# A change to a kernel

A Trainium2 kernel in raw Bass. Each change is traced through the code before it is run; then its result is given, and at the end why.

## The inputs

From the reference program:

~~~python
kernel_name = 'mk_gps_d2_gnn_r16_7c58ec'
~~~

The reference program's inputs, by name, type and shape:

~~~text
x: float32 [6250, 256]
src: int32 [100000]
dst: int32 [100000]
edge_weight: float32 [100000]
L0_gnn_w1: float32 [256, 256]
L0_gnn_gamma1: float32 [256]
L0_gnn_beta1: float32 [256]
L0_gnn_w2: float32 [256, 256]
L0_gnn_eps_weight: float32 [1]
L0_gnn_gamma_h: float32 [256]
L0_gnn_beta_h: float32 [256]
L0_mix_Wq: float32 [4, 256, 256]
L0_mix_Wk: float32 [4, 256, 256]
L0_mix_Wv: float32 [4, 256, 256]
L0_mix_Wo: float32 [4, 256, 256]
L0_mix_bo: float32 [4, 256]
L0_mix_ln1_g: float32 [4, 256]
L0_mix_ln1_b: float32 [4, 256]
L0_mix_W1: float32 [4, 256, 1024]
L0_mix_b1: float32 [4, 1024]
L0_mix_W2: float32 [4, 1024, 256]
L0_mix_b2: float32 [4, 256]
L0_mix_ln2_g: float32 [4, 256]
L0_mix_ln2_b: float32 [4, 256]
L0_ffn_router_w: float32 [8, 256]
L0_ffn_w1: float32 [8, 256, 256]
L0_ffn_b1: float32 [8, 256]
L0_ffn_w2: float32 [8, 256, 256]
L0_ffn_b2: float32 [8, 256]
L1_gnn_W_layer: float32 [256, 256]
L1_gnn_b_layer: float32 [256]
L1_gnn_w_a1: float32 [1, 256]
L1_gnn_b_a1: float32 [1]
L1_gnn_w_a2: float32 [1, 256]
L1_gnn_b_a2: float32 [1]
L1_mix_ln1_g: float32 [256]
L1_mix_ln1_b: float32 [256]
L1_mix_Wx: float32 [256, 256]
L1_mix_bx: float32 [256]
L1_mix_Wq: float32 [32, 4]
L1_mix_Wk: float32 [32, 4]
L1_mix_Wv: float32 [32, 32]
L1_mix_Wo: float32 [256, 256]
L1_mix_bo: float32 [256]
L1_mix_ln2_g: float32 [256]
L1_mix_ln2_b: float32 [256]
L1_mix_W1: float32 [256, 1024]
L1_mix_b1: float32 [1024]
L1_mix_W2: float32 [1024, 256]
L1_mix_b2: float32 [256]
L1_ffn_attention_mask: float32 [8, 1, 1, 256]
L1_ffn_wr: float32 [256, 1]
L1_ffn_br: float32 [1]
L1_ffn_w1: float32 [256, 1024]
L1_ffn_b1: float32 [1024]
L1_ffn_w2: float32 [1024, 256]
L1_ffn_b2: float32 [256]
~~~

## The kernel

This version passes the check below. Parts that the changes do not touch are left out, as marked.

~~~python
from contextlib import ExitStack, contextmanager
import numpy as np
import concourse.bass as bass
from concourse import mybir
F32 = mybir.dt.float32
I32 = mybir.dt.int32
BF16 = mybir.dt.bfloat16
ALU = mybir.AluOpType
ACT = mybir.ActivationFunctionType
AX_X = mybir.AxisListType.X
ds = bass.ds
P = 128
N = 6250
D = 256
# ... lines 15 to 18 left out
NCH = N // CW
# ... lines 20 to 29 left out
class Phase:
# ... lines 31 to 36 left out
    def sb(self, name, shape, dt=F32):
        return self.ctx.enter_context(self.nc.sbuf_tensor(f"{self.name}_{name}", shape, dt))
    def ps(self, name, shape, dt=F32):
        return self.ctx.enter_context(self.nc.psum_tensor(f"{self.name}_{name}", shape, dt))
    def sem(self, name):
        s = self.nc.alloc_semaphore(f"{self.name}_{name}")
        self.sems.append(s)
        return s
# ... lines 45 to 114 left out
HB = NODES // P
PB = 4
NB = 110
# ... lines 118 to 122 left out
class Edges:
    def __init__(self, nc, scratch, keep, sums, orders, table_d):
        def sb(ctx, name, shape, dt=F32):
            return ctx.enter_context(nc.sbuf_tensor(f"edges_{name}", shape, dt))
        self.nc, self.orders, self.table_d = nc, orders, table_d
        self.place = [None, sb(keep, "place1", [P, ET], I32)]
        self.record = [None, sb(keep, "record1", [P, ET, 3])]
        self.acc, self.bucket = sb(sums, "acc", [P, HB, D + 1]), sb(scratch, "bucket", [1, NPR], I32)
        self.rec, self.idx = sb(scratch, "rec", [P, ST, 3]), sb(scratch, "idx", [P, ST], I32)
        self.one = [sb(scratch, f"one{b}", [P, 2 * PB, P]) for b in range(2)]
# ... lines 133 to 140 left out
        sem = lambda name: nc.alloc_semaphore(f"edges_{name}")
# ... lines 142 to 144 left out
        self.landed = [sem(f"landed{q}") for q in range(GR)]
        self.scaled, self.onehot, self.summed, self.added = (sem(n) for n in ("scaled", "onehot", "summed", "added"))
    def dve_rank(self, dve, v):
        vec, mask, run = self.nc.vector, self.mask, self.run
        def select(v):
            if v >= 3:
                dve.wait_ge(self.picked, v - 2)
            vec.tensor_scalar(mask[v % 3][:, :], self.hi[:, :], float(v), None, ALU.is_equal).then_inc(self.masked, 1)
# ... lines 153 to 156 left out
        if v < HB:
# ... lines 158 to 160 left out
            vec.tensor_tensor_scan(run[v % 2][:, :], mask[v % 3][:, :], mask[v % 3][:, :], self.base[:, v:v + 1], ALU.add, ALU.bypass).then_inc(self.scanned, 1)
        if v:
# ... lines 163 to 165 left out
            vec.copy_predicated(self.pos[:, :], mask[(v - 1) % 3][:, :].bitcast(mybir.dt.uint16), run[(v - 1) % 2][:, :]).then_inc(self.picked, 1)
    def dve_place(self, dve):
        vec, rank_i = self.nc.vector, self.place[1]
        dve.wait_ge(self.picked, HB)
        vec.tensor_scalar(rank_i[:, :], self.pos[:, :], -1.0, None, ALU.add).then_inc(self.placed, 1)
        dve.wait_ge(self.placed, 1)
        vec.tensor_scalar(self.lane_i[:, :], rank_i[:, :], P - 1, None, ALU.bitwise_and).then_inc(self.placed, 1)
        vec.tensor_scalar(self.tile_i[:, :], rank_i[:, :], 7, None, ALU.logical_shift_right).then_inc(self.placed, 1)
        dve.wait_ge(self.placed, 3)
        vec.scalar_tensor_tensor(rank_i[:, :], self.lane_i[:, :], float(ST), self.tile_i[:, :], ALU.mult, ALU.add).then_inc(self.placed, 1)
# ... lines 176 to 203 left out
    def pool_prepare(self, pool):
# ... lines 205 to 211 left out
        nc.gpsimd.tensor_copy(self.idx[:, :], self.rec[:, :, 1]).then_inc(self.ready, 1)
        pool.wait_ge(self.ready, GR + 1)
    def pool_gather(self, pool, n):
        if n >= GR:
            pool.wait_ge(self.summed, (n - GR + 1) * PB)
        for j in range(2 * PB):
            t = n * 2 * PB + j
            self.nc.gpsimd.indirect_dma_start(self.g[n % GR][:, j, 0:D], None, self.table_d, bass.IndirectOffsetOnAxis(self.idx[:, t:t + 1], 0)).then_inc(
                self.landed[n % GR], 16)
    def dve_select(self, dve, n):
        if n == 0:
            dve.wait_ge(self.ready, GR + 1)
        if n >= 2:
            dve.wait_ge(self.summed, (n - 1) * PB)
        T8 = 2 * PB
        self.nc.vector.tensor_tensor(self.one[n % 2][:, :, :], self.iota_t[:, None, :].to_broadcast([P, T8, P]),
                                     self.rec[:, n * T8:(n + 1) * T8, 0:1].to_broadcast([P, T8, P]), ALU.is_equal).then_inc(self.onehot, 1)
    def dve_add(self, dve, u, s_ps):
        h = dve.value_load(self.bucket[0:1, u:u + 1], min_val=0, max_val=HB - 1)
        dve.wait_ge(self.summed, u + 1)
        if u:
            dve.wait_ge(self.added, u)
        self.nc.vector.tensor_tensor(self.acc[:, ds(h, 1), :], self.acc[:, ds(h, 1), :], s_ps[u % 2][:, None, 0:D + 1], ALU.add).then_inc(self.added, 1)
    def act_scale(self, act, n):
        if n == 0:
            act.wait_ge(self.ready, GR + 1)
        act.wait_ge(self.landed[n % GR], (n // GR + 1) * (32 * PB))
# ... lines 239 to 242 left out
    def pe_sum(self, pe, u, s_ps):
        n, k = u // PB, u % PB
        if k == 0:
            pe.wait_ge(self.onehot, n + 1)
            pe.wait_ge(self.scaled, n + 1)
        if u >= 2:
            pe.wait_ge(self.added, u - 1)
        for t in range(2):
            mm = self.nc.tensor.matmul(s_ps[u % 2][:, 0:D + 1], self.one[n % 2][:, 2 * k + t, :], self.g[n % GR][:, 2 * k + t, :], start=(t == 0), stop=(t == 1))
        mm.then_inc(self.summed, 1)
def open_stage(nc, name, x_d, table_d, keys, weights, orders, edges, c_d):
    S = range(2)
    with Phase(nc, name) as ph:
# ... lines 256 to 262 left out
        ident, eps_t = ph.sb("ident", [P, P]), ph.sb("eps", [P, 1])
# ... lines 264 to 281 left out
        split, counted, summed, laid = ([ph.sem(f"{n}{s}") for s in S] for n in ("split", "counted", "summed", "laid"))
        masked, scanned, picked, placed, signed = ph.sem("masked"), ph.sem("scanned"), ph.sem("picked"), ph.sem("placed"), ph.sem("signed")
# ... lines 284 to 287 left out
        def _(sp):
# ... lines 289 to 297 left out
            for c in range(NCH):
# ... lines 299 to 306 left out
                sp.dma_start(rows_of(table_d, c), row[c % 3][:, :, :]).then_inc(row_saved[c % 3], 16)
            for s in S:
                sp.wait_ge(laid[s], 10)
                sp.dma_start(orders[s][1].rearrange("(p j) -> p j", j=PB), bucket_i[s][0:NB, :]).then_inc(saved, 16)
# ... lines 311 to 315 left out
        def _(dve):
# ... lines 317 to 362 left out
            def counts(s):
                dve.wait_ge(signed, HB * (s + 1))
# ... lines 365 to 368 left out
            def lay_out(s):
                dve.wait_ge(summed[s], 1)
# ... lines 371 to 386 left out
                nc.vector.tensor_tensor(passed[s][:, :, :], cum[s][:, None, :].to_broadcast([P, PB, HB]),
                                        number[:, :].unsqueeze(2).to_broadcast([P, PB, HB]), ALU.is_le).then_inc(laid[s], 1)
                dve.wait_ge(laid[s], 7)
                nc.vector.tensor_reduce(in_bucket[s][:, :], passed[s][:, :, :], AX_X, ALU.add).then_inc(laid[s], 1)
# ... lines 391 to 428 left out
        def _(act):
            def root(c):
# ... lines 431 to 435 left out
                nc.scalar.activation(rstd[c % 2][:, :], dev[c % 2][:, :], ACT.Exp, scale=-0.5).then_inc(inverted, 1)
            def compare(s, v):
                n = HB * s + v
                if n >= 2:
                    act.wait_ge(signed, n - 1)
                nc.scalar.activation(signs[n % 2][:, :], hi[s][:, :], ACT.Sign, bias=half[:, v:v + 1], accum_out=above[s][:, v:v + 1]).then_inc(signed, 1)
# ... lines 442 to 455 left out
        def _(pe):
            pe.wait_ge(ident_in, 16)
            def total(s):
# ... lines 459 to 462 left out
                nc.tensor.matmul(sums[s][:, 64:64 + HB], ones[:, :], count[s][:, :], start=True, stop=True).then_inc(summed[s], 1)
# ... lines 464 to 477 left out
        def _(pool):
            nc.gpsimd.memset(edges.acc[:, :, :], 0.0).then_inc(cleared, 1)
# ... lines 480 to 491 left out
class RowNorm:
    def __init__(self, nc, ph, x, ident, turned_ps, gain, offset, eps=1e-5, by_exp=False, depth=2, read=None):
        self.depth, self.read = depth, read
        self.nc, self.x, self.ident, self.ps, self.gain, self.offset, self.by_exp, self.eps = nc, x, ident, turned_ps, gain, offset, by_exp, eps
# ... lines 496 to 516 left out
    def act_root(self, act, n, b):
# ... lines 518 to 525 left out
        self.nc.scalar.activation(self.rstd[b][:, :], self.dev[b][:, :], ACT.Exp, scale=-0.5).then_inc(self.inverted, 1)
    def dve_norm(self, dve, n, b):
# ... lines 528 to 533 left out
        if self.read is not None:
            dve.wait_ge(self.read, n + START - self.depth + 1)
# ... lines 536 to 555 left out
def attend_rows(nc, name, span, edges, first, x_d, qT_d, mixer, c_d, gain_d, offset_d, wq_d, wk_d, wv_d, wo_d, bo_d):
    KH, KP, R, scale = 2, P, 32, 32 ** -0.25
    NQ = D // R
    with SpanPhase(nc, name, span) as ph:
        x = [ph.sb(f"x{b}", [TT, 2, D]) for b in range(2)]
        ident, blocks, eighth, bo, diag = ph.sb("ident", [P, P]), ph.sb("blocks", [KP, KH, P]), ph.sb("eighth", [P, P]), ph.sb("bo", [P, 2]), ph.sb("diag", [P, 2, P])
# ... lines 562 to 565 left out
        kmax, run, nbias, fade, ksum = ([ph.sb(f"{n}{b}", [KP, KH]) for b in range(2)] for n in ("kmax", "run", "nbias", "fade", "ksum"))
# ... lines 567 to 573 left out
        s_ps = [ph.ps(f"s_ps{k}", [P, 512]) for k in range(2)]
# ... lines 575 to 591 left out
        def _(sp):
# ... lines 593 to 597 left out
            def save(c):
                sp.wait_ge(qT_copied, c + NOW)
                sp.dma_start(qT_d[:, :, ds(c * CW, CW)], qT[c % 2][:, :, :]).then_inc(q_saved[c % 2], 16)
# ... lines 601 to 679 left out
        def _(act):
# ... lines 681 to 686 left out
            for c in range(NCH):
# ... lines 688 to 697 left out
                last.then_inc(faded, 1)
# ... lines 699 to 702 left out
                nc.scalar.activation(qe[b][:], qs[b][:], ACT.Exp, scale=scale).then_inc(q_exp, 1)
# ... lines 704 to 726 left out
        def _(dve):
# ... lines 728 to 740 left out
            def added(c, k):
# ... lines 742 to 750 left out
            for c in range(NCH):
# ... lines 752 to 754 left out
                nc.vector.tensor_reduce(kmax[b][:, :], kps, AX_X, ALU.max).then_inc(k_maxed, 1)
                dve.wait_ge(k_maxed, c + NOW)
                dve.wait_ge(k_run, c + PREV)
                dve.wait_ge(faded, c + PREV)
# ... lines 759 to 761 left out
                nc.vector.tensor_scalar(nbias[b][:, :], run[b][:, :], -scale, None, ALU.mult).then_inc(k_bias, 1)
# ... lines 763 to 765 left out
                nc.vector.tensor_reduce(qmax[b][:, :], qps, AX_X, ALU.max).then_inc(q_maxed, 1)
# ... lines 767 to 777 left out
                nc.vector.tensor_reduce(qsum[b][:, :], qe[b][:], AX_X, ALU.add).then_inc(q_summed, 1)
# ... lines 779 to 785 left out
                dve.wait_ge(faded, c + NOW)
# ... lines 787 to 803 left out
def forward_rows(nc, name, span, edges, first, rank, KH, KP, x_d, qT_d, mixer, out_d, c_d, gain_d, offset_d, w1_d, b1_d, w2_d, b2_d):
    F = 4 * D
    FG = F // P
    with (SpanPhase(nc, name, span) if span else Phase(nc, name)) as ph:
# ... lines 808 to 813 left out
        ident, ones, diag, b2row = ph.sb("ident", [P, P]), ph.sb("ones", [P, TT]), ph.sb("diag", [P, 2, P]), ph.sb("b2row", [TT, D])
# ... lines 815 to 817 left out
        s_ps = [ph.ps(f"s_ps{k}", [P, 512]) for k in range(2)]
# ... lines 819 to 830 left out
        def _(sp):
            for b in range(2):
                sp.sem_inc(saved[b], 16)
            def load(c, b):
                sp.dma_start(q[b][:, :, :], qT_d[:, :, ds(c * CW, CW)]).then_inc(loaded[b], 16)
# ... lines 836 to 915 left out
        def _(dve):
# ... lines 917 to 927 left out
            def added(c, k):
# ... lines 929 to 964 left out
def attend_low(nc, name, span, x_d, qT_d, mixer, c_d, gain_d, offset_d, wx_d, bx_d, wq_d, wk_d, wv_d, wo_d, bo_d):
    KP, R, NQ = 32, 4, 8
    with SpanPhase(nc, name, span) as ph:
        x = [ph.sb(f"x{b}", [TT, 2, D]) for b in range(3)]
        ident, blocks, eighth, diag = ph.sb("ident", [P, P]), ph.sb("blocks", [KP, D]), ph.sb("eighth", [P, KP]), ph.sb("diag", [P, 2, P])
# ... lines 970 to 975 left out
        kmax, run, nbias, fade, ksum = ([ph.sb(f"{n}{b}", [KP, 1]) for b in range(2)] for n in ("kmax", "run", "nbias", "fade", "ksum"))
# ... lines 977 to 986 left out
        (k_made, q_made, ekT_made, sum_made, qT_made, k_maxed, k_run, k_bias, q_plus, q_maxed, q_less, q_exp, q_summed, q_rec, q_normed, k_exp, faded,
         ekT_copied, qT_copied, sum_added, total_added) = (ph.loop_sem(n) for n in (
             "k_made", "q_made", "ekT_made", "sum_made", "qT_made", "k_maxed", "k_run", "k_bias", "q_plus", "q_maxed", "q_less", "q_exp", "q_summed",
             "q_rec", "q_normed", "k_exp", "faded", "ekT_copied", "qT_copied", "sum_added", "total_added"))
        started, ended, turned, scaled, fed_made, fed_plus, ctx_made, masked, ctx_turned, ctx_copied, mixed, kept = (ph.sem(n) for n in (
            "started", "ended", "turned", "scaled", "fed_made", "fed_plus", "ctx_made", "masked", "ctx_turned", "ctx_copied", "mixed", "kept"))
        ln = RowNorm(nc, ph, x, ident, turn_ps, gain, offset, by_exp=True, depth=3, read=sum_made)
# ... lines 994 to 1000 left out
        def _(sp):
# ... lines 1002 to 1008 left out
            def save(c):
                sp.wait_ge(qT_copied, c + NOW)
                sp.dma_start(qT_d[:, :, ds(c * CW, CW)], qT[c % 2][:, :, :]).then_inc(q_saved[c % 2], 16)
# ... lines 1012 to 1096 left out
        def _(act):
# ... lines 1098 to 1108 left out
            for c in range(NCH):
# ... lines 1110 to 1113 left out
                nc.scalar.activation(ek[b][:, :], kps, ACT.Exp, bias=nbias[b][:, 0:1], accum_out=ksum[b][:, 0:1]).then_inc(k_exp, 1)
                act.wait_ge(sum_added, c + OLD)
                nc.scalar.activation(fade[b][:, :], run[1 - b][:, :], ACT.Exp, bias=nbias[b][:, 0:1]).then_inc(faded, 1)
# ... lines 1117 to 1120 left out
                nc.scalar.activation(qe[b][:], qs[b][:], ACT.Exp).then_inc(q_exp, 1)
# ... lines 1122 to 1134 left out
            for k in range(2):
                last = nc.scalar.activation(means[:, k, :], k_ps[:, k * P:k * P + KP], ACT.Identity, bias=offset[:, k:k + 1], scale=gain[:, k:k + 1])
# ... lines 1137 to 1147 left out
        def _(dve):
# ... lines 1149 to 1167 left out
            def sums_added(c, b):
                dve.wait_ge(sum_made, c + NOW)
                dve.wait_ge(sum_added, c + PREV)
                nc.vector.scalar_tensor_tensor(sumt[:, :], sumt[:, :], fade[b][:, 0:1], sums, ALU.mult, ALU.add).then_inc(sum_added, 1)
            dve.wait_ge(started, 7)
            dve.wait_ge(folded, 2)
            for c in range(NCH):
# ... lines 1175 to 1177 left out
                nc.vector.tensor_reduce(kmax[b][:, :], kps, AX_X, ALU.max).then_inc(k_maxed, 1)
                dve.wait_ge(k_maxed, c + NOW)
                dve.wait_ge(k_run, c + PREV)
                dve.wait_ge(faded, c + PREV)
# ... lines 1182 to 1190 left out
                nc.vector.tensor_reduce(qmax[b][:, :], qb[b][:], AX_X, ALU.max).then_inc(q_maxed, 1)
# ... lines 1192 to 1201 left out
                nc.vector.tensor_reduce(qsum[b][:, :], qe[b][:], AX_X, ALU.add).then_inc(q_summed, 1)
# ... lines 1203 to 1205 left out
                dve.wait_ge(faded, c + NOW)
                dve.wait_ge(total_added, c + PREV)
                nc.vector.scalar_tensor_tensor(total[:, :], total[:, :], fade[b][:, 0:1], ksum[b][:, :], ALU.mult, ALU.add).then_inc(total_added, 1)
# ... lines 1209 to 1223 left out
GR = 5
EARLY_ROWS = 13
def bucket_rows(nc, sp, order, rec, bucket, loaded):
    sp.dma_start(rec[:, 0:ST, :], order[0].rearrange("(p t) c -> p t c", p=P)).then_inc(loaded, 16)
# ... lines 1228 to 1234 stand in the diff
            return ctx.enter_context(nc.sbuf_tensor(f"messages_{name}", shape, dt))
        self.nc, self.order, self.table_d = nc, order, table_d
        self.acc, self.ident, self.bucket = sb("acc", [P, HB, D + 1], ctx=held), sb("ident", [P, P], ctx=held), sb("bucket", [1, NPR], I32)
# ... lines 1238 to 1244 stand in the diff
        self.heldT = [sb(f"heldT{b}", [P, T8, P], BF16) for b in range(2)]
        self.stays, self.a1_c, self.look = sb("stays", [P, NPR]), sb("a1_c", [P, NPR]), sb("look", [P, NPR, LOOK], BF16)
# ... lines 1247 to 1266 stand in the diff
        pool.dma_start(self.bucket[0:1, :], order[1].rearrange("(o u) -> o u", o=1)).then_inc(self.loaded, 16)
        pool.wait_ge(self.loaded, 32)
        nc.gpsimd.tensor_copy(self.idx[:, :], self.rec[:, :, 1]).then_inc(self.ready, 1)
# ... lines 1270 to 1281 stand in the diff
        if n == 0:
            dve.wait_ge(self.ready, 2)
        if n >= ONES:
# ... lines 1285 to 1301 stand in the diff
        vec, b = self.nc.vector, n % 2
        now, new = slice(n * PB, (n + 1) * PB), slice(n * PB + 1, (n + 1) * PB + 1)
        dve.wait_ge(self.peaked, 2 * n + 2)
        if n:
            dve.wait_ge(self.raw, n)
        vec.tensor_tensor_scan(self.best[:, new], self.stays[:, now], self.peak[b][:, :], self.best[:, n * PB:n * PB + 1], ALU.mult, ALU.max).then_inc(self.chained, 1)
# ... lines 1308 to 1310 left out
        vec.tensor_tensor(self.mraw[b][:, :], self.best[:, new], self.a1_c[:, now], ALU.add).then_inc(self.raw, 1)
# ... lines 1312 to 1314 left out
        vec.scalar_tensor_tensor(self.m32[b][:, :], self.mraw[b][:, :], 0.01, self.mraw[b][:, :], ALU.mult, ALU.max).then_inc(self.maxed, 1)
        dve.wait_ge(self.maxed, n + 1)
        vec.tensor_copy(self.look[:, now, 3], self.m32[b][:, :]).then_inc(self.m_hi, 1)
        dve.wait_ge(self.m_hi, n + 1)
        vec.tensor_tensor(self.look[:, now, 4], self.m32[b][:, :], self.look[:, now, 3], ALU.subtract).then_inc(self.m_mid, 1)
        dve.wait_ge(self.m_mid, n + 1)
        vec.tensor_tensor(self.m[:, new], self.look[:, now, 3], self.look[:, now, 4], ALU.add).then_inc(self.m_sum, 1)
# ... lines 1322 to 1324 left out
        vec.tensor_tensor(self.drop[b][:, :], self.m[:, now], self.m[:, new], ALU.subtract).then_inc(self.dropped, 1)
    def dve_exponents(self, dve, n):
        if not 0 <= n < NB:
            return
        vec, b = self.nc.vector, n % 2
# ... lines 1330 to 1340 stand in the diff
        if n >= 2:
            dve.wait_ge(self.exped, n - 1)
        vec.tensor_tensor(self.d[b][:, :], self.lz[b][:, :], self.found[b][:, :, 1], ALU.subtract).then_inc(self.less, 1)
    def dve_weight(self, dve, n):
        if not 0 <= n < NB:
            return
        one = self.one[n % ONES]
        dve.wait_ge(self.held_s, n + 1)
        dve.wait_ge(self.exped, n + 1)
        self.nc.vector.tensor_tensor(one[:, :, :], one[:, :, :], self.ev[n % 2][:, :].unsqueeze(2).to_broadcast([P, T8, P]), ALU.mult).then_inc(self.weighted, 1)
    def dve_add(self, dve, n, k):
        if not 0 <= n < NB:
            return
        u = n * PB + k
        h = dve.value_load(self.bucket[0:1, u:u + 1], min_val=0, max_val=HB - 1)
        if k == 0:
            dve.wait_ge(self.faded, n + 1)
# ... lines 1358 to 1364 stand in the diff
            return
        act.wait_ge(self.onehot, n + 1)
        act.wait_ge(self.shifted, n + 1)
        if n:
            act.wait_ge(self.hturned, 2 * n)
        for j in range(T8):
            ins = self.nc.scalar.activation(self.held[:, j, :], self.one[n % ONES][:, j, :], ACT.Copy, scale=self.a2s[n % 2][:, j:j + 1])
        ins.then_inc(self.held_s, 1)
    def act_sign(self, act, n, k):
        if not 0 <= n < NB:
            return
# ... lines 1376 to 1382 stand in the diff
        b = n % 2
        act.wait_ge(self.dropped, n + 1)
        if n >= 2:
# ... lines 1386 to 1394 stand in the diff
        act.wait_ge(self.less, n + 1)
        if n >= 2:
            act.wait_ge(self.weighted, n - 1)
        self.nc.scalar.activation(self.ev[n % 2][:, :], self.d[n % 2][:, :], ACT.Exp).then_inc(self.exped, 1)
    def pe_turn(self, pe, n, k):
        if not 0 <= n < NB:
# ... lines 1401 to 1420 stand in the diff
            return
        u = n * PB + k
        pe.wait_ge(self.weighted, n + 1)
# ... lines 1424 to 1430 stand in the diff
        ones = ph.sb("ones", [1, P])
        a1_rows, a2_rows, a1_t = ph.sb("a1_rows", [HB, P]), ph.sb("a2_rows", [NT, TT]), ph.sb("a1_t", [P, NPR])
        bucket_row, bucket_f, is_bucket = ph.sb("bucket_row", [P, NPR], I32), ph.sb("bucket_f", [P, NPR]), ph.sb("is_bucket", [HB, NPR])
        rest, low, least, number, spare = ph.sb("rest", [P, NPR]), ph.sb("low", [NT, 1]), ph.sb("least", [1, 1]), ph.sb("number", [P, 1]), ph.sb("spare", [P, P])
        p_ps, t_ps = ph.ps("p_ps", [P, 512]), ph.ps("t_ps", [P, 512])
        loaded, edge0, pre, found0 = (ph.sem(n) for n in ("loaded", "edge0", "pre", "found0"))
        ident, iota_t, look, shift, stays = ms.ident, ms.iota_t, ms.look, ms.shift, ms.stays
# ... lines 1438 to 1440 left out
        def _(sp):
            sp.wait_ge(edge0, 1)
            for to, src in ((iota_t[:, :], c_d["iota"]), (ident[:, :], c_d["ident"]), (a1_rows[0:HB - 1, :], scores_d[1, 0:FULL].rearrange("(h l) -> h l", l=P)),
                            (a1_rows[HB - 1:HB, 0:N - FULL], scores_d[1, FULL:N].rearrange("(o l) -> o l", o=1)),
                            (a2_rows[:, :], scores_d[0].rearrange("(t p) -> t p", p=TT)), (bucket_row[:, :], ms.order[1].partition_broadcast(P))):
# ... lines 1446 to 1460 left out
        def _(dve):
            nc.vector.memset(a1_rows[:, :], 0.0).then_inc(edge0, 1)
            nc.vector.memset(ones[:, :], 1.0).then_inc(edge0, 1)
            nc.vector.memset(ms.best[:, 0:1], 0.0).then_inc(edge0, 1)
            nc.vector.memset(ms.m[:, 0:1], 0.0).then_inc(edge0, 1)
            nc.vector.memset(stays[:, 0:1], 0.0).then_inc(edge0, 1)
            nc.vector.memset(look[:, :, 5:6], 0.0).then_inc(edge0, 1)
            nc.vector.memset(ms.acc[:, :, :], 0.0).then_inc(edge0, 1)
# ... lines 1469 to 1472 left out
            step(nc.vector.tensor_reduce(low[:, :], a2_rows[:, :], AX_X, ALU.min))
            dve.wait_ge(found0, 1)
            step(nc.vector.tensor_reduce(least[:, :], p_ps[0:1, 0:NT], AX_X, ALU.min))
            step(nc.vector.tensor_tensor_reduce(spare[:, :], ident[:, :], iota_t[:, :], 1.0, 0.0, ALU.mult, ALU.add, number[:, :]))
            dve.wait_ge(found0, 2)
            step(nc.vector.tensor_scalar(shift[:, 0:1], p_ps[:, 64:65], -1.0, 1.0, ALU.mult, ALU.add))
            step(nc.vector.tensor_scalar(shift[:, 1:2], p_ps[:, 64:65], -1.0, None, ALU.add))
# ... lines 1480 to 1485 left out
            step(nc.vector.tensor_scalar(ms.a1_c[:, :], a1_t[:, :], shift[:, 1:2], None, ALU.add))
            step(nc.vector.tensor_copy(look[:, :, 0], a1_t[:, :]))
            dve.wait_ge(pre, 11)
            step(nc.vector.tensor_tensor(rest[:, :], a1_t[:, :], look[:, :, 0], ALU.subtract))
            dve.wait_ge(pre, 12)
            step(nc.vector.tensor_copy(look[:, :, 1], rest[:, :]))
            dve.wait_ge(pre, 13)
            step(nc.vector.tensor_tensor(look[:, :, 2], rest[:, :], look[:, :, 1], ALU.subtract))
            dve.wait_ge(pre, 14)
            dve.wait_ge(edge0, 7)
def forward_messages(nc, name, span, ms, KH, KP, x_d, qT_d, mixer, out_d, c_d, gain_d, offset_d, w1_d, b1_d, w2_d, b2_d):
    F = 4 * D
    FG = F // P
    STEPS = 4
    with SpanPhase(nc, name, span) as ph:
# ... lines 1501 to 1505 left out
        ident, ones, diag, b2row = ms.ident, ph.sb("ones", [P, TT]), ph.sb("diag", [P, 2, P]), ph.sb("b2row", [TT, D])
        gain, offset, b2, b1 = ph.sb("gain", [P, 2]), ph.sb("offset", [P, 2]), ph.sb("b2", [P, 2]), ph.sb("b1", [P, FG])
        w1, w2 = ph.sb("w1", [P, 2, F]), ph.sb("w2", [P, FG, D])
        a_ps, y_ps = ph.ps("a_ps", [P, 512]), ph.ps("y_ps", [P, 512])
        f_ps = [ph.ps(f"f_ps{i}", [P, 512]) for i in range(2)]
        ms.banks(ph)
# ... lines 1512 to 1522 left out
        def _(sp):
            def load(c, b):
                sp.dma_start(q[b][:, :, :], qT_d[:, :, ds(c * CW, CW)]).then_inc(loaded[b], 16)
# ... lines 1526 to 1539 left out
        def _(pe):
# ... lines 1541 to 1546 left out
                    for k in range(KH):
                        mm = nc.tensor.matmul(aps[:, t, :], q[b][:, k, t * TT:(t + 1) * TT], mixer[0:KP, k, :], start=(k == 0), stop=(k == KH - 1))
                mm.then_inc(a_made, 1)
# ... lines 1550 to 1562 stand in the diff
                mm = nc.tensor.matmul(y_ps[0:TT, k * P:(k + 1) * P], ones[:, :], diag[:, k, :], start=True, stop=True)
            mm.then_inc(b2_made, 1)
            pe.wait_ge(weights, 16 * len(loads))
# ... lines 1566 to 1568 left out
            for c in range(NCH):
                b, s = c % 2, STEPS * c - 2
# ... lines 1571 to 1596 left out
                step(s + 2, next_attention, lambda: lower_part(0, 0))
                step(s + 3, lambda: lower_part(0, 1), lambda: lower_part(1, 0))
                if c + 1 < NCH:
# ... lines 1600 to 1606 stand in the diff
            act.preload_act_table_set("natural_log_exp_and_others")
            act.wait_ge(ln.eps_ready, 1)
            act.wait_ge(weights, 16 * len(loads))
            ln.act_root(act, 0, 0)
            ln.act_affine(act, 0, 0, up_done)
            def step(s, first, second, reload=False):
                ms.act_sign(act, s + 1, 0)
                first()
                ms.act_sign(act, s + 1, 1)
                ms.act_held(act, s + 2)
# ... lines 1617 to 1619 left out
                ms.act_fade(act, s + 1)
                ms.act_exp(act, s)
            for c in range(NCH):
                b, s = c % 2, STEPS * c - 2
# ... lines 1624 to 1635 left out
                        ln.act_affine(act, c + 1, 1 - b, up_done)
                step(s, lambda: curve(0), lambda: curve(1), reload=True)
                step(s + 1, lambda: curve(2), lambda: curve(3), reload=True)
# ... lines 1639 to 1645 stand in the diff
            def attention(c, b):
                dve.wait_ge(loaded[b], c // 2 * 32 + 32)
                dve.wait_ge(a_made, c + NOW)
# ... lines 1649 to 1656 left out
                    dve.wait_ge(saved[b], c // 2 * 16)
                nc.vector.tensor_tensor(y[b][:, :, :], x[b][:, :, :], b2row[:, None, :].to_broadcast([TT, 2, D]), ALU.add).then_inc(b2_added, 1)
            def step(s, first, second):
# ... lines 1660 to 1674 stand in the diff
            dve.wait_ge(weights, 16 * len(loads))
            for k in range(2):
                nc.vector.tensor_scalar(diag[:, k, :], ident[:, :], b2[:, k:k + 1], None, ALU.mult).then_inc(prep, 1)
# ... lines 1678 to 1682 left out
            for c in range(NCH):
                b, s = c % 2, STEPS * c - 2
# ... lines 1685 to 1699 left out
                    nc.vector.tensor_tensor(y[c % 2][:, :, :], yps, y[c % 2][:, :, :], ALU.add).then_inc(y_added, 1)
                step(s, last_output, lambda: None)
                step(s + 1, lambda: None, lambda: None)
# ... lines 1703 to 1709 stand in the diff
    def __init__(self, ph, x_d, xn_d, mix_d, c_d, router_d, w1_d, w2_d, b1_d, b2_d):
        NE, E2 = 8, self.SHOWN
        self.x = [ph.sb(f"x{b}", [P, 2, CW]) for b in range(3)]
        self.xn, self.mix = ([ph.sb(f"{n}{b}", [TT, 2, D]) for b in range(3)] for n in ("xn", "mix"))
        self.ident, self.router, self.before = ph.sb("ident", [P, P]), ph.sb("router", [P, 2, NE]), ph.sb("before", [TT, NE, NE])
# ... lines 1715 to 1731 left out
def message_layer(nc, name, ahead, edges, xn_d, u_d, norm_d, factors, c_d, eps_d, w1_d, w2_d, g1_d, o1_d, g2_d, o2_d, spread):
# ... lines 1733 to 1742 left out
    with Phase(nc, name) as ph:
        acc = edges.acc
        ident, w1, w2, epsw, eps_t = ph.sb("ident", [P, P]), ph.sb("w1", [P, 2, D]), ph.sb("w2", [P, 2, D]), ph.sb("epsw", [P, 1]), ph.sb("eps", [P, 1])
# ... lines 1746 to 1753 left out
        o_ps, m_ps = ([ph.ps(f"{n}{b}", [P, 512]) for b in range(3)] for n in ("o_ps", "m_ps"))
        d_ps = ph.ps("d_ps", [P, 512])
# ... lines 1756 to 1828 left out
        def _(act):
# ... lines 1830 to 1851 left out
            for c in range(NCH):
                after(act, u_made, c - 2)
                for h in range(2):
                    ins = nc.scalar.activation(y[c % 3][:, h, 0:CW], z[:, h, c * CW:(c + 1) * CW], ACT.Relu, bias=shift1[:, h:h + 1], scale=scale1[:, h:h + 1])
# ... lines 1856 to 1858 left out
        def _(dve):
            def join(g):
# ... lines 1861 to 1863 left out
                nc.vector.scalar_tensor_tensor(yr[g % 3][0:lanes, 0:tiles, :], xn[g % 3][0:lanes, 0:tiles, :], epsw[0:lanes, 0:1],
                                               acc[0:lanes, 2 * g:2 * g + tiles, 0:D], ALU.mult, ALU.add).then_inc(joined, 1)
# ... lines 1866 to 1869 left out
            def factors_of(k, statted, gain, offset, scale, shift):
# ... lines 1871 to 1878 left out
                nc.vector.tensor_tensor(scale, inv[:, :], gain[:, :], ALU.mult).then_inc(sem, 1)
                dve.wait_ge(sem, 3)
                nc.vector.tensor_tensor(t[:, :], mv[:, :, 0], scale, ALU.mult).then_inc(sem, 1)
                dve.wait_ge(sem, 4)
                nc.vector.tensor_tensor(shift, offset[:, :], t[:, :], ALU.subtract).then_inc(sem, 1)
                dve.wait_ge(sem, 5)
            nc.vector.memset(eps_t[:, :], 1e-5).then_inc(eps_set, 1)
            nc.vector.tensor_scalar(deg[:, :], acc[:, :, D], 1.0, None, ALU.max).then_inc(counted, 1)
# ... lines 1887 to 1905 left out
def experts_project(nc, name, ahead, u_d, factors, x2_d, rows_d, table_d, w1_d, w2_d, w_d, b_d, wa_d, ba_d, a_d, edges, spread):
# ... lines 1907 to 1913 left out
    with Phase(nc, name) as ph:
# ... lines 1915 to 1917 left out
        ident, router, before, b1, b2 = ahead.ident, ahead.router, ahead.before, ahead.b1, ahead.b2
# ... lines 1919 to 1925 left out
        acc = [ph.sb(f"acc{b}", [TT, 2, D]) for b in range(4)]
# ... lines 1927 to 1939 left out
        turn_ps, l_ps, r_ps = ph.ps("turn_ps", [P, 512]), ph.ps("l_ps", [P, 512]), ph.ps("r_ps", [P, 512])
        f_ps, y_ps = [ph.ps(f"f_ps{b}", [P, 512]) for b in range(3)], [ph.ps(f"y_ps{b}", [P, 512]) for b in range(2)]
# ... lines 1942 to 1952 left out
        statted1, aggred1, rooted1, inverted1, normed1, n1_turned, n1_copied, made, added, scored = (ph.sem(n) for n in (
            "statted1", "aggred1", "rooted1", "inverted1", "normed1", "n1_turned", "n1_copied", "made", "added", "scored"))
# ... lines 1955 to 1967 left out
        def _(sp):
# ... lines 1969 to 1981 left out
            for c in range(NCH + 2):
                if 3 <= c + 3 < NCH:
                    load(c + 3)
                if 0 <= c - 2 < NCH:
                    sp.wait_ge(added, 2 * (c - 2) + 2)
                    sp.dma_start(rows_of(table_d, c - 2), row[c % 2][:, :, 0:D + 2]).then_inc(h_saved[c % 2], 16)
# ... lines 1988 to 1990 left out
                if c < NCH:
                    sp.wait_ge(y_read, SLOTS_OF * (c + 1))
                    sp.dma_start(rows_of(x2_d, c), acc[c % 4][:, :, :]).then_inc(x2_saved[c % 4], 16)
# ... lines 1994 to 2003 left out
        def _(pe):
# ... lines 2005 to 2056 left out
            def fall(n):
# ... lines 2058 to 2109 left out
        def _(act):
# ... lines 2111 to 2118 left out
            def roots(c0, c1, c2):
# ... lines 2120 to 2125 left out
                if c1 is not None:
                    act.wait_ge(less, c1 + 1)
                    after(act, comb_ready, c1 - 1)
                    nc.scalar.activation(ex[c1 % 2][:, :, :], les[c1 % 2][:, :, :], ACT.Exp).then_inc(exped, 1)
                if c0 is not None:
                    act.wait_ge(rooted0, c0 + 1)
                    after(act, t_made, c0 - 1)
                    nc.scalar.activation(rstd0[c0 % 2][:, :], dev0[c0 % 2][:, :], ACT.Exp, scale=-0.5).then_inc(inverted0, 1)
                if c2 is not None:
                    act.wait_ge(rooted1, c2 + 1)
                    after(act, normed1, c2 - 1)
                    nc.scalar.activation(rstd1[c2 % 2][:, :], dev1[c2 % 2][:, :], ACT.Exp, scale=-0.5).then_inc(inverted1, 1)
# ... lines 2138 to 2185 left out
        def _(dve):
# ... lines 2187 to 2211 left out
            def rows0(c):
# ... lines 2213 to 2222 left out
                nc.vector.tensor_tensor(acc[c % 4][:, :, :], x1[c % 2][:, :, :], t[c % 2][:, :, :], ALU.add).then_inc(t_made, 1)
# ... lines 2224 to 2255 left out
            def begin(c):
# ... lines 2257 to 2259 left out
                nc.vector.tensor_tensor(acc[c % 4][:, :, :], acc[c % 4][:, :, :], yps[m % 2], ALU.add).then_inc(y_read, 1)
# ... lines 2261 to 2287 left out
            def plus_bias(c, j):
# ... lines 2289 to 2292 left out
                nc.vector.tensor_tensor(row[c % 2][:, j, :], r_ps[0:TT, 0:WE], bias[:, :], ALU.add).then_inc(added, 1)
                if j == 1:
                    dve.wait_ge(added, 2 * c + 2)
# ... lines 2296 to 2351 left out
def close_tokens(nc, name, ms, out_d, mix_d, add_d, c_d, wr_d, br_d, w1_d, b1_d, w2_d, b2_d):
# ... lines 2353 to 2366 left out
    with Phase(nc, name) as ph:
        acc, ident = ms.acc, ms.ident
# ... lines 2369 to 2377 left out
        dev, rstd, plus, shift, wraw = (ph.sb(n, [P, HB]) for n in ("dev", "rstd", "plus", "shift", "wraw"))
# ... lines 2379 to 2387 left out
        rooted, inverted, shifted = (ph.sem(n) for n in ("rooted", "inverted", "shifted"))
# ... lines 2389 to 2423 left out
        def _(pe):
# ... lines 2425 to 2445 left out
            def fall(c, j, half):
# ... lines 2447 to 2507 left out
        def _(act):
# ... lines 2509 to 2514 left out
            def rows_made(c):
# ... lines 2516 to 2519 left out
                act.wait_ge(shifted, group + 1)
# ... lines 2521 to 2584 left out
        def _(dve):
            def scale(n):
# ... lines 2587 to 2628 left out
            def invert(k):
# ... lines 2630 to 2634 left out
                nc.vector.scalar_tensor_tensor(shift[:, a:e], mv[:, a:e, 0], -1.0, rstd[:, a:e], ALU.mult, ALU.mult).then_inc(shifted, 1)
# ... lines 2636 to 2710 left out
            nc.vector.tensor_scalar(floor[:, :], acc[:, :, D], 1e-30, None, ALU.max).then_inc(spread, 1)
# ... lines 2712 to 2737 left out
def network(nc, a, out_d, parts=None):
# ... lines 2739 to 2744 left out
    orders = [[dram(f"sorted_{n}", [SLOTS, 3]), nc.dram_tensor(f"bucket_{n}", [NPR], I32).ap()] for n in ("dst", "src")]
# ... lines 2746 to 2756 left out
    with nc.Block() as block:
        span = Span(nc, "mixer", block)
        @block.gpsimd
        def _(pool):
            edges.pool_spread_first(pool)
            edges.pool_prepare(pool)
            for n in range(NB):
                edges.pool_gather(pool, n)
                if n in behind:
                    pool.wait_ge(edges.landed[n % GR], 16 * 2 * PB * (n // GR + 1))
# ... lines 2767 to 2789 left out
    held, later = ExitStack(), ExitStack()
    ms = Messages(nc, held, later, orders[1], h_rows)
# ... lines 2792 to 2871 left out
~~~

## The check

Each version is built for the chip and then run in the instruction-level simulator with its race detector on. The run must end, and the outputs must be finite and agree with the reference within bounds. A version can fail by a data race, a semaphore race, a deadlock, NaN or inf, wrong values, a read of memory that it has not written, or a refusal by the build. The simulator fills memory that was never written with NaN and refuses most reads of bytes that still belong to an earlier tile.

## Change 1, to the kernel above

~~~diff
--- before.py
+++ after.py
@@ -1228,7 +1228,11 @@
     sp.dma_start(bucket[0:1, :], order[1].rearrange("(o u) -> o u", o=1)).then_inc(loaded, 16)
 LOOK = 6
 T8 = 2 * PB
-HELD, ONES = 1, 4
+ONES = 5
+ROWS = 6
+LAG = 2
+FADES = 4
+LOOK_AT = 288
 class Messages:
     def __init__(self, nc, held, ctx, order, table_d):
         def sb(name, shape, dt=F32, ctx=ctx):
@@ -1238,7 +1242,7 @@
         self.lane, self.idx = sb("lane", [P, ST]), sb("idx", [P, ST], I32)
         with ExitStack() as early:
             self.rec = sb("rec", [P, ST, 3], ctx=early)
-        self.g = [sb(f"g{q}", [P, T8, D + 2]) for q in range(GR)]
+        self.g = [sb(f"g{q}", [P, T8, D + 2]) for q in range(ROWS)]
         self.iota_t = sb("iota", [P, P])
         self.one = [sb(f"one{b}", [P, T8, P]) for b in range(ONES)]
         self.held = sb("held", [P, T8, P])
@@ -1247,20 +1251,21 @@
         self.best, self.m, self.shift = sb("best", [P, NPR + 1]), sb("m", [P, NPR + 1]), sb("shift", [P, 2])
         self.a2s, self.peak, self.mraw, self.m32, self.drop, self.fall = ([sb(f"{n}{b}", [P, w]) for b in range(2)] for n, w in (
             ("a2s", T8), ("peak", PB), ("mraw", PB), ("m32", PB), ("drop", PB), ("fall", PB)))
-        self.fade = [sb(f"fade{b}", [P, PB]) for b in range(3)]
+        self.fade = [sb(f"fade{b}", [P, PB]) for b in range(FADES)]
         self.found, self.z, self.lz, self.d, self.ev = ([sb(f"{n}{b}", s) for b in range(2)] for n, s in (
             ("found", [P, T8, 2]), ("z", [P, T8]), ("lz", [P, T8]), ("d", [P, T8]), ("ev", [P, T8])))
         sem = lambda name: nc.alloc_semaphore(f"messages_{name}")
         self.loaded, self.ready = sem("loaded"), sem("ready")
-        self.landed = [sem(f"landed{q}") for q in range(GR)]
+        self.landed = [sem(f"landed{q}") for q in range(ROWS)]
         (self.onehot, self.shifted, self.held_s, self.hturned, self.signed, self.peaked, self.chained, self.raw, self.maxed, self.m_hi, self.m_mid,
          self.m_sum, self.dropped, self.fallen, self.faded, self.looked, self.read, self.zs, self.lzs, self.less, self.exped, self.weighted, self.summed,
          self.added) = (sem(n) for n in (
              "onehot", "shifted", "held_s", "hturned", "signed", "peaked", "chained", "raw", "maxed", "m_hi", "m_mid",
              "m_sum", "dropped", "fallen", "faded", "looked", "read", "zs", "lzs", "less", "exped", "weighted", "summed", "added"))
     def banks(self, ph):
-        self.hT_ps, self.look_ps = ph.ps("hT_ps", [P, 512]), ph.ps("look_ps", [P, 512])
+        self.hT_ps = [ph.ps(f"hT_ps{k}", [P, 512]) for k in range(2)]
         self.s_ps = [ph.ps(f"s_ps{k}", [P, 512]) for k in range(2)]
+        self.look_ps = [p[:, LOOK_AT:LOOK_AT + T8 * LOOK] for p in self.s_ps]
     def pool_prepare(self, pool):
         nc, order = self.nc, self.order
         pool.dma_start(self.rec[:, :, :], order[0].rearrange("(p t) c -> p t c", p=P)).then_inc(self.loaded, 16)
@@ -1270,12 +1275,12 @@
         nc.gpsimd.tensor_copy(self.lane[:, :], self.rec[:, :, 0]).then_inc(self.ready, 1)
         pool.wait_ge(self.ready, 2)
     def pool_gather(self, pool, n):
-        if n >= GR:
-            pool.wait_ge(self.summed, (n - GR + 1) * PB)
+        if n >= ROWS:
+            pool.wait_ge(self.summed, (n - ROWS + 1) * PB)
         for j in range(T8):
             t = n * T8 + j
-            self.nc.gpsimd.indirect_dma_start(self.g[n % GR][:, j, :], None, self.table_d, bass.IndirectOffsetOnAxis(self.idx[:, t:t + 1], 0)).then_inc(
-                self.landed[n % GR], 16)
+            self.nc.gpsimd.indirect_dma_start(self.g[n % ROWS][:, j, :], None, self.table_d, bass.IndirectOffsetOnAxis(self.idx[:, t:t + 1], 0)).then_inc(
+                self.landed[n % ROWS], 16)
     def dve_hold(self, dve, n):
         if not 0 <= n < NB:
             return
@@ -1285,17 +1290,17 @@
             dve.wait_ge(self.summed, (n - ONES + 1) * PB)
         self.nc.vector.tensor_tensor(self.one[n % ONES][:, :, :], self.iota_t[:, None, :].to_broadcast([P, T8, P]),
                                      self.lane[:, n * T8:(n + 1) * T8].unsqueeze(2).to_broadcast([P, T8, P]), ALU.is_equal).then_inc(self.onehot, 1)
-        dve.wait_ge(self.landed[n % GR], (n // GR + 1) * (16 * T8))
+        dve.wait_ge(self.landed[n % ROWS], (n // ROWS + 1) * (16 * T8))
         if n >= 2:
             dve.wait_ge(self.held_s, n - 1)
-        self.nc.vector.tensor_scalar(self.a2s[n % 2][:, :], self.g[n % GR][:, :, D + 1], self.shift[:, 0:1], 1.0, ALU.add, ALU.max).then_inc(self.shifted, 1)
+        self.nc.vector.tensor_scalar(self.a2s[n % 2][:, :], self.g[n % ROWS][:, :, D + 1], self.shift[:, 0:1], 1.0, ALU.add, ALU.max).then_inc(self.shifted, 1)
     def dve_peak(self, dve, n, k):
         if not 0 <= n < NB:
             return
         if n >= 2:
             dve.wait_ge(self.chained, n - 1)
-        dve.wait_ge(self.signed, 2 * n + k + 1)
-        self.nc.vector.tensor_reduce(self.peak[n % 2][:, 2 * k:2 * k + 2], self.hT_ps[:, :].rearrange("p (u e) -> p u e", u=2), AX_X, ALU.max).then_inc(self.peaked, 1)
+        dve.wait_ge(self.hturned, 2 * n + k + 1)
+        self.nc.vector.tensor_reduce(self.peak[n % 2][:, 2 * k:2 * k + 2], self.hT_ps[k][:, :].rearrange("p (u e) -> p u e", u=2), AX_X, ALU.max).then_inc(self.peaked, 1)
     def dve_chain(self, dve, n):
         if not 0 <= n < NB:
             return
@@ -1330,11 +1335,11 @@
         dve.wait_ge(self.looked, n + 1)
         if n >= 2:
             dve.wait_ge(self.less, n - 1)
-        vec.tensor_reduce(self.found[b][:, :, :], self.look_ps[:, 0:T8 * LOOK].rearrange("p (j k c) -> p j k c", k=2, c=3), AX_X, ALU.add).then_inc(self.read, 1)
+        vec.tensor_reduce(self.found[b][:, :, :], self.look_ps[n % 2].rearrange("p (j k c) -> p j k c", k=2, c=3), AX_X, ALU.add).then_inc(self.read, 1)
         dve.wait_ge(self.read, n + 1)
         if n >= 2:
             dve.wait_ge(self.lzs, n - 1)
-        vec.tensor_tensor(self.z[b][:, :], self.found[b][:, :, 0], self.g[n % GR][:, :, D + 1], ALU.add).then_inc(self.zs, 1)
+        vec.tensor_tensor(self.z[b][:, :], self.found[b][:, :, 0], self.g[n % ROWS][:, :, D + 1], ALU.add).then_inc(self.zs, 1)
         dve.wait_ge(self.zs, n + 1)
         vec.scalar_tensor_tensor(self.lz[b][:, :], self.z[b][:, :], 0.01, self.z[b][:, :], ALU.mult, ALU.max).then_inc(self.lzs, 1)
         dve.wait_ge(self.lzs, n + 1)
@@ -1358,7 +1363,7 @@
         dve.wait_ge(self.summed, u + 1)
         if u:
             dve.wait_ge(self.added, u)
-        self.nc.vector.scalar_tensor_tensor(self.acc[:, ds(h, 1), :], self.acc[:, ds(h, 1), :], self.fade[n % 3][:, k:k + 1], self.s_ps[u % 2][:, None, 0:D + 1],
+        self.nc.vector.scalar_tensor_tensor(self.acc[:, ds(h, 1), :], self.acc[:, ds(h, 1), :], self.fade[n % FADES][:, k:k + 1], self.s_ps[u % 2][:, None, 0:D + 1],
                                             ALU.mult, ALU.add).then_inc(self.added, 1)
     def act_held(self, act, n):
         if not 0 <= n < NB:
@@ -1376,7 +1381,7 @@
         if n >= 2:
             act.wait_ge(self.looked, n - 1)
         act.wait_ge(self.hturned, 2 * n + k + 1)
-        self.nc.scalar.activation(self.heldT[n % 2][:, k * PB:(k + 1) * PB, :], self.hT_ps[:, :].rearrange("p (j e) -> p j e", j=PB), ACT.Sign).then_inc(self.signed, 1)
+        self.nc.scalar.activation(self.heldT[n % 2][:, k * PB:(k + 1) * PB, :], self.hT_ps[k][:, :].rearrange("p (j e) -> p j e", j=PB), ACT.Sign).then_inc(self.signed, 1)
     def act_fade(self, act, n):
         if not 0 <= n < NB:
             return
@@ -1386,9 +1391,9 @@
             act.wait_ge(self.faded, n - 1)
         self.nc.scalar.activation(self.fall[b][:, :], self.drop[b][:, :], ACT.Relu, scale=-1.0).then_inc(self.fallen, 1)
         act.wait_ge(self.fallen, n + 1)
-        if n >= 3:
-            act.wait_ge(self.added, (n - 2) * PB)
-        self.nc.scalar.activation(self.fade[n % 3][:, :], self.fall[b][:, :], ACT.Exp, scale=-1.0).then_inc(self.faded, 1)
+        if n >= FADES:
+            act.wait_ge(self.added, (n - FADES + 1) * PB)
+        self.nc.scalar.activation(self.fade[n % FADES][:, :], self.fall[b][:, :], ACT.Exp, scale=-1.0).then_inc(self.faded, 1)
     def act_exp(self, act, n):
         if not 0 <= n < NB:
             return
@@ -1401,20 +1406,21 @@
             return
         if k == 0:
             pe.wait_ge(self.held_s, n + 1)
-        if n or k:
-            pe.wait_ge(self.peaked, 2 * n + k)
+        if n:
+            pe.wait_ge(self.peaked, 2 * n + k - 1)
+            pe.wait_ge(self.signed, 2 * n + k - 1)
         for j in range(PB):
-            mm = self.nc.tensor.transpose(self.hT_ps[:, j * P:(j + 1) * P], self.held[:, k * PB + j, :], self.ident[:, :])
+            mm = self.nc.tensor.transpose(self.hT_ps[k][:, j * P:(j + 1) * P], self.held[:, k * PB + j, :], self.ident[:, :])
         mm.then_inc(self.hturned, 1)
     def pe_look(self, pe, n):
         if not 0 <= n < NB:
             return
         pe.wait_ge(self.m_mid, n + 1)
         pe.wait_ge(self.signed, 2 * n + 2)
-        if n:
-            pe.wait_ge(self.read, n)
+        if n >= 2:
+            pe.wait_ge(self.read, n - 1)
         for j in range(T8):
-            mm = self.nc.tensor.matmul(self.look_ps[:, j * LOOK:(j + 1) * LOOK], self.heldT[n % 2][:, j, :], self.look[:, n * PB + j // 2, :], start=True, stop=True)
+            mm = self.nc.tensor.matmul(self.look_ps[n % 2][:, j * LOOK:(j + 1) * LOOK], self.heldT[n % 2][:, j, :], self.look[:, n * PB + j // 2, :], start=True, stop=True)
         mm.then_inc(self.looked, 1)
     def pe_sum(self, pe, n, k):
         if not 0 <= n < NB:
@@ -1424,7 +1430,7 @@
         if u >= 2:
             pe.wait_ge(self.added, u - 1)
         for t in range(2):
-            mm = self.nc.tensor.matmul(self.s_ps[u % 2][:, 0:D + 1], self.one[n % ONES][:, 2 * k + t, :], self.g[n % GR][:, 2 * k + t, 0:D + 1], start=(t == 0), stop=(t == 1))
+            mm = self.nc.tensor.matmul(self.s_ps[u % 2][:, 0:D + 1], self.one[n % ONES][:, 2 * k + t, :], self.g[n % ROWS][:, 2 * k + t, 0:D + 1], start=(t == 0), stop=(t == 1))
         mm.then_inc(self.summed, 1)
 def prepare_messages(nc, name, span, ms, scores_d, c_d):
     with SpanPhase(nc, name, span) as ph:
@@ -1550,13 +1556,13 @@
             def step(s, first, second):
                 ms.pe_turn(pe, s + 1, 0)
                 first()
-                ms.pe_sum(pe, s - 1, 0)
-                ms.pe_sum(pe, s - 1, 1)
+                ms.pe_sum(pe, s - LAG, 0)
+                ms.pe_sum(pe, s - LAG, 1)
                 ms.pe_turn(pe, s + 1, 1)
                 second()
                 ms.pe_look(pe, s)
-                ms.pe_sum(pe, s - 1, 2)
-                ms.pe_sum(pe, s - 1, 3)
+                ms.pe_sum(pe, s - LAG, 2)
+                ms.pe_sum(pe, s - LAG, 3)
             attention(0, 0)
             pe.wait_ge(prep, 3)
             for k in range(2):
@@ -1600,7 +1606,7 @@
                     pe.wait_ge(a_added, c + 1 + NOW)
                     ln.pe_turn(pe, c + 1, 1 - b)
                 lower_part(1, 1)
-            for s in range(STEPS * NCH - 2, NB + 1):
+            for s in range(STEPS * NCH - 2, NB + LAG):
                 step(s, lambda: None, lambda: None)
         @block.scalar
         def _(act):
@@ -1639,7 +1645,7 @@
                 step(s + 2, lambda: None, root)
                 step(s + 3, lambda: None, lambda: None)
                 affine()
-            for s in range(STEPS * NCH - 2, NB + 1):
+            for s in range(STEPS * NCH - 2, NB + LAG):
                 step(s, lambda: None, lambda: None)
         @block.vector
         def _(dve):
@@ -1660,15 +1666,15 @@
                 ms.dve_hold(dve, s + 2)
                 ms.dve_peak(dve, s + 1, 0)
                 first()
-                ms.dve_add(dve, s - 1, 0)
-                ms.dve_add(dve, s - 1, 1)
+                ms.dve_add(dve, s - LAG, 0)
+                ms.dve_add(dve, s - LAG, 1)
                 ms.dve_peak(dve, s + 1, 1)
                 ms.dve_chain(dve, s + 1)
                 second()
                 ms.dve_exponents(dve, s)
-                ms.dve_add(dve, s - 1, 2)
+                ms.dve_add(dve, s - LAG, 2)
                 ms.dve_weight(dve, s)
-                ms.dve_add(dve, s - 1, 3)
+                ms.dve_add(dve, s - LAG, 3)
             ln.dve_start(dve)
             nc.vector.memset(ones[:, :], 1.0).then_inc(prep, 1)
             attention(0, 0)
@@ -1703,7 +1709,7 @@
                 step(s + 2, next_rows, lambda: None)
                 step(s + 3, next_norm, next_bias)
             finish(NCH - 1)
-            for s in range(STEPS * NCH - 2, NB + 1):
+            for s in range(STEPS * NCH - 2, NB + LAG):
                 step(s, lambda: None, lambda: None)
 class Ahead:
     SHOWN = 2
~~~

### Trace

1. The hunks in order.
- Constants: `HELD` goes; `ONES` 4→5; new `ROWS=6`, `LAG=2`, `FADES=4`, `LOOK_AT=288`.
- `g`, `landed`: `GR`=5 → `ROWS`=6 slots. `fade`: 3 → 4.
- `banks`: `hT_ps` becomes two banks; `look_ps` loses its bank and becomes columns 288..335 of `s_ps[0]` and `s_ps[1]`.
- `pool_gather`, `dve_hold`, z read, `pe_sum`: index `n % ROWS`.
- `dve_peak`: waits `hturned` instead of `signed`, reads `hT_ps[k]`. `act_sign` reads `hT_ps[k]`.
- `dve_exponents`, `pe_look`: `look_ps[n % 2]`; the PE waits for `read` at n-1.
- `dve_add`, `act_fade`: `n % FADES`.
- `pe_turn`: waits `peaked` and `signed` at 2n+k-1.
- Steps: sums and adds for s-`LAG`; tail loops end at `NB + LAG`.

2. Space and banks. Each partition gains one `g` slot (8·258·4 = 8256 B), one `one` slot (4096 B) and 16 B of `fade`, 12368 B in all. The full SBUF total cannot be formed because many allocations are left out. The printed PSUM names are `a_ps`, `y_ps`, two `f_ps`, two `hT_ps` and two `s_ps`, 8 banks; the old set was also 8. The look columns occupy bytes 1152..1344 of a 2048-byte bank, and sums occupy bytes 0..1028, so their bytes do not overlap.

3. Gather ring. Can a row slot be overwritten early? Gather n=6 waits `summed` ≥ 4, all sums of block 0. Those waited for `weighted` ≥ 1, which follows block 0's z read. Block 6 then expects `landed[0]` ≥ 2·128 = 256. Middle: n=50 waits (50-5)·4 = 180, block 44 complete. Last: n=109 waits 416, block 103 complete. It closes on `pool.wait_ge(self.summed, (n - ROWS + 1) * PB)`.

4. One-hot and fade rings. `dve_hold` for n=5 waits `summed` ≥ 4, block 0. In step s it holds n=s+2 and needs block s-3, which the PE sums in step s-1. `act_fade` for n=4 waits `added` ≥ 4, block 0, the former owner of slot 0. In step s, n=s+1 needs `added` ≥ 4(s-2), again block s-3. Both rings fit a lag of two, so neither overwrite survives.

5. Is there a wait cycle in step s? PE `pe_sum(s-2,0)` and `(s-2,1)` need `weighted` s-1 and at most `added` 4(s-2), from earlier steps. `pe_turn(s+1,1)` needs `peaked` and `signed` at 2s+2, from step s-1. That gives DVE its peak and chain, and ACT its sign and `act_held(s+2)`. `pe_look(s)` needs `m_mid` s+1 from step s-1 and gives DVE `dve_exponents(s)`. `pe_sum(s-2,2)` needs only the add of `(s-2,0)`; `(s-2,3)` needs that of `(s-2,1)`. `act_exp(s)` then serves `dve_weight(s)`. The printed waits form no cycle. The tail reaches s=111 and closes add 109; with the out-of-range guards the other calls return.

6. Transposes. `pe_turn(1,0)` waits `peaked` ≥ 1 and `signed` ≥ 1, the two reads of bank 0 in block 0. `pe_turn(1,1)` waits ≥ 2, the two reads of bank 1. For n=50, k=1, both waits are 100. Overwriting `hT_ps[k]` therefore follows both readers. The write-after-read question closes on the two `pe.wait_ge` lines.

7. Can the two readers of `hT_ps[k]` meet? Before, DVE had `dve.wait_ge(self.signed, 2 * n + k + 1)`, so its read began after ACT's. Now DVE has `dve.wait_ge(self.hturned, 2 * n + k + 1)` and ACT has `act.wait_ge(self.hturned, 2 * n + k + 1)`. For n=0, k=0 both are released by the same increment, `hturned`=1. ACT's `Sign` and DVE's `tensor_reduce` both read the whole bank on 128 partitions, with nothing between them. The Trainium skill's PSUM page states that two different engines on one bank and quadrant at once collide, ScalarE read against VectorE read included, with wrong data for the readers. This is an unordered pair on one bank; it stays open as a fault, though it is read against read.

8. Does sharing a bank between look and sums disturb accumulation? `start=True` in `pe_look` clears written bits of the whole bank, not its data. `pe_sum` issues t=0 and t=1 back to back on the PE, and no look matmul stands between them. Finished sums at columns 0..256 keep their data, and look results keep theirs when a sum starts. Values are therefore undisturbed by the flags.

9. Does the PE write a shared bank while DVE reads it? Take s=4. DVE `dve_add(2,0)` is u=8 and reads `s_ps[0]` after `summed` ≥ 9. The PE, having issued `pe_sum(2,0)`, goes on: `pe_sum(2,1)` waits `added` ≥ 8, that is u=0..7, not u=8. `pe_turn(5,1)` waits block 4's peak and sign. `pe_look(4)` writes `look_ps[0]`, bank `s_ps[0]`, after `m_mid` ≥ 5, `signed` ≥ 10 and `read` ≥ 3, all from DVE and ACT work of step 3 or before. No wait makes it follow the add of u=8 (`added` ≥ 9). Odd s repeats this on bank 1 with u=4(s-2)+1.

10. The other direction, same s=4. `dve_exponents(4)` reads `look_ps[0]` after `looked` ≥ 5. The next PE item after that look is `pe_sum(2,2)`, u=10, into `s_ps[0]`, waiting `added` ≥ 9. That is `dve_add(2,0)`, which DVE issues before `dve_exponents(4)`. No wait on `read` ≥ 5 stands before `pe_sum(2,2)`. So the matmul into bank 0 may run while VectorE reduces columns 288..335 of bank 0. Odd s has the same gap with `pe_sum(s-2,3)` only once the add of `(s-2,1)` is done, which also precedes the reduce. Both operations become ready around the same look, so overlap is likely. The skill's rule is to guard PSUM by bank and quadrant, not by address; disjoint columns do not save it.

11. Look ring bytes themselves. `pe_look(n)` waits `read` ≥ n-1, meaning block n-2, the last user of that half, has been read. For n=2 this is 1. It closes for bytes but says nothing about the sums sharing the bank.

12. Weighing. Rings, counts and progress close. What remains is missing order at bank level: VectorE against ScalarE on `hT_ps[k]` from the first block, and TensorE writes against VectorE reads in the `s_ps` banks from the early steps on. No printed wait separates either pair. The first is released by one shared increment; the second is the stronger kind, a write against a read. The remaining doubt is how strictly the detector treats disjoint columns and read pairs, and the unprinted SBUF total. The forecast is a PSUM bank conflict.

Verdict before the run: it fails with a data race (chance of passing: 36 in 100).

### Result

The version failed with a data race.

~~~text
PsumBankConflict: PSUM bank conflict (core 0): Activation READ(forward1_hT_ps0) and the earlier DVE READ(forward1_hT_ps0) both use PSUM bank 4, partitions 0-31, and nothing orders them: the earlier instruction is DVE instruction #5940 and engine Activation is only synchronized with DVE instructions through #5937.
Prior Instruction I-67711 : DVE TensorReduce wait:S[messages_hturned]>=1 out=[dt.float32@messages_peak0_set:[[4, 128], [1, 2]]] in=[dt.float32@forward1_hT_ps0_set:[[512, 128], [256, 2], [1, 256]]] op=AluOpType.max axis=AxisListType.X  update:S[messages_peaked]++1
Current Instruction I-64231 : ACT Activation wait:S[messages_hturned]>=1 out=[dt.bfloat16@messages_heldT0_set:[[1024, 128], [1, 512]]] in=[dt.float32@forward1_hT_ps0_set:[[512, 128], [1, 512]], 0, 1, 0] func=ActivationFunctionType.Sign  update:S[messages_signed]++1
~~~

## Trying a fix

Step 7 found it: both instructions wait only for `messages_hturned` >= 1, and Activation knows DVE through #5937, not #5940, in bank 4. `dve_peak` needs its `signed` wait back. Steps 9 and 10 show the same missing order in `s_ps`; both directions need waits.

~~~diff
--- before.py
+++ after.py
@@ -1300,5 +1300,5 @@
         if n >= 2:
             dve.wait_ge(self.chained, n - 1)
-        dve.wait_ge(self.hturned, 2 * n + k + 1)
+        dve.wait_ge(self.signed, 2 * n + k + 1)
         self.nc.vector.tensor_reduce(self.peak[n % 2][:, 2 * k:2 * k + 2], self.hT_ps[k][:, :].rearrange("p (u e) -> p u e", u=2), AX_X, ALU.max).then_inc(self.peaked, 1)
     def dve_chain(self, dve, n):
@@ -1420,4 +1420,5 @@
         if n >= 2:
             pe.wait_ge(self.read, n - 1)
+            pe.wait_ge(self.added, (n - 2) * PB + 1 + n % 2)
         for j in range(T8):
             mm = self.nc.tensor.matmul(self.look_ps[n % 2][:, j * LOOK:(j + 1) * LOOK], self.heldT[n % 2][:, j, :], self.look[:, n * PB + j // 2, :], start=True, stop=True)
@@ -1427,4 +1428,5 @@
             return
         u = n * PB + k
+        pe.wait_ge(self.read, min(n + 2 + k // 2, NB))
         pe.wait_ge(self.weighted, n + 1)
         if u >= 2:
~~~

ScalarE now reads each transpose bank before VectorE. A look follows the last add on its bank, and a sum follows the latest look's reduce, including block 0's second sum against look 1; `min` caps the tail at 110. VectorE issues those adds and reduces without needing the waiting matmuls, so no cycle is expected. Left-out callbacks and a further hidden conflict remain the risk; no space is added. Chance of passing: 86 in 100.

The patched version passed the check.

The pass, not run on a chip, confirms the three edits together; no run tested either `s_ps` edit alone. The patch cures the fault and keeps the two transpose banks, the rings and the lag. It gives up overlap of the two `hT_ps[k]` readers and some look and sum overlap. It orders slightly too much: for odd n, `pe_sum(n, 2)` writes bank 0 but waits for a reduce on bank 1.

## Why change 1 failed

The rule that decides the case is in the Trainium skill's PSUM page: two engines on one bank and quadrant must be ordered, even read against read. The page measures ScalarE-read with VectorE-read as a collision in which the readers mostly get wrong data, so an overlap in time is a fault on a chip too.

The trace in hindsight. Step 7 decided it, and it holds. The result settles one doubt of step 12: the detector does treat two reads as a conflict. It also shows that the version builds, so the unformed SBUF total was no obstacle.

How the detector treats disjoint columns in steps 9 and 10 stays not run, since the failure came first on `hT_ps`. By the printed lines those gaps are real, though the left-out callbacks of the steps could add order; the patched version orders them in any case. Step 10 took the gap within one step and did not look across steps: `pe_sum(0, 1)` waits `weighted` ≥ 1, which does not by itself cover the reduce of look 1 in the same bank.

To carry over. When a change replaces a wait on another reader of a PSUM bank by a wait on the bank's writer, check that the two readers are still ordered. On trn2 ScalarE and VectorE reads of one bank and quadrant collide when they overlap in time, and disjoint columns do not separate them.
